# A change to a kernel

A Trainium2 kernel in raw Bass. Each change is traced through the code before it is run; then its result is given, and at the end why.

## The inputs

From the reference program:

~~~python
kernel_name = 'mk_cond_seq_d1_seqx_r2_440f1b'
~~~

The reference program's inputs, by name, type and shape:

~~~text
x: float32 [8, 512, 576]
cond_1152: float32 [8, 576]
L0_cond_qkv_w: float32 [576, 1728]
L0_cond_qkv_b: float32 [1728]
L0_cond_out_w: float32 [576, 576]
L0_cond_out_b: float32 [576]
L0_cond_w1: float32 [576, 2304]
L0_cond_b1: float32 [2304]
L0_cond_w2: float32 [2304, 576]
L0_cond_b2: float32 [576]
L0_cond_ada_w: float32 [576, 3456]
L0_cond_ada_b: float32 [3456]
~~~

## The kernel

This version passes the check below. Parts that the changes do not touch are left out, as marked.

~~~python
import concourse.bass as bass
from concourse import mybir
F32 = mybir.dt.float32
F32R = mybir.dt.float32r
ACT = mybir.ActivationFunctionType
ALU = mybir.AluOpType
AX_X = mybir.AxisListType.X
B, T, D = 8, 512, 576
H, HD = 16, 36
E = 4 * D
P = 128
EPS = 1e-6
NT = T // P
NK = 5
TAIL = D - 4 * P
DP = NK * P
NQ = 4
HQ = H // NQ
NC = 2 * D // P
QW = HQ * HD
UN = 2 * H
VW = 2 * HD + 1
MW = HD + 2
HALF = D // 2
NJ = E // P
YA = 256
YB = D - YA
T_BANK = (1, 0, 1, 0, 0)
SCALE = float(HD) ** -0.5
RAW = E
# ... lines 31 to 40 left out
def slot_writes(b, c):
    return b * 16 * (5 - c % 2) + 16 * (c // 2) + 16
class Layout:
    def __init__(self, nc, base):
        self.nc, self.at = nc, base
    def tile(self, name, shape, dtype=F32):
        n = 4
        for s in shape[1:]:
            n *= s
        t = self.nc.alloc_sbuf_tensor_at(name, shape, dtype, offset=self.at)
        self.at += (n + 31) // 32 * 32
        return t
def f32(ap):
    return ap.bitcast(F32)
# ... lines 55 to 58 left out
        for k, unit in enumerate((8, 8, 9, 10, 11)):
# ... lines 60 to 63 left out
        for c, unit in enumerate((13, 15, 18, 21, 24, 27, 30)):
            jobs[unit].append(("P", c))
        for t, unit in enumerate((19, 22, 25, 28)):
# ... lines 67 to 71 left out
def in_order(jobs):
    return [j for k in list(range(UN)) + ["flush"] for j in jobs[k]]
PROLOGUE = ([("T", k) for k in range(NK)] + [("P", c) for c in range(NC - 1)]
            + [("V", 0, t) for t in range(NT)] + [("V", 1, 0), ("V", 1, 1), ("M", 0)])
JOBS = {True: unit_jobs(True), False: unit_jobs(False)}
N_BODY = len(in_order(JOBS[True]))
# ... lines 78 to 83 stand in the diff
    def full(self, job):
        return self.first + self.jobs.index(job) + 1
    def before(self, job):
        earlier = [j for j in self.jobs[:self.jobs.index(job)] if self.bank(j) == self.bank(job)]
        return earlier[-1] if earlier else None
    def bank(self, job):
# ... lines 90 to 92 left out
def conditioned_block(nc, x, cond_t, wqk, bqk, wv, bv, wo, bo, w1, b1, w2, b2, ada_w, ada_b, out):
    base = (nc.sbuf_base + 63) // 64 * 64
    lay = Layout(nc, base)
    sem = nc.alloc_semaphore
    mods = nc.dram_tensor("mods", [6, B, D], F32, kind="Internal").ap()
    qk_scr = nc.dram_tensor("qk_scr", [B, 2, 2 * D, T], F32, kind="Internal").ap()
    x1 = nc.dram_tensor("x1", [B, T, D], F32, kind="Internal").ap()
    bias_o = nc.dram_tensor("bias_o", [D], F32, kind="Internal").ap()
    ident = lay.tile("ident", [P, P])
    stats = lay.tile("stats", [P, NT, 2, 6])
    moments = lay.tile("moments", [P, NT, 2])
# ... lines 104 to 110 stand in the diff
    bqk_sb = lay.tile("bqk_sb", [P, NC])
# ... lines 112 to 143 stand in the diff
    a_end = lay.at
    lay.at = e_at
    e_f = lay.tile("e_f", [P, 2, 2 * T])
# ... lines 147 to 183 stand in the diff
    scs = nc.alloc_psum_tensor("scs", [P, 2, 512], F32)
    y_pair = pv
    y_own = [sct[:, 0, :], sct[:, 1, :], scs[:, 0, :], scs[:, 1, :]]
    def at_psum(t, part):
        return scs[:, t % 2, :] if part == 0 else pv[t % 2][:, 0:P]
# ... lines 189 to 195 stand in the diff
    s_mod_row = sem("s_mod_row")
    s_mod_out = [sem(f"s_mod_out{i}") for i in range(2)]
    s_bo_full = sem("s_bo_full")
# ... lines 199 to 202 left out
    mm_full = sem("mm_full")
    xn_in = sem("xn_in")
    xr_in = sem("xr_in")
    modt_in = sem("modt_in")
    m2_in = sem("m2_in")
    c2_done = sem("c2_done")
    chain = sem("chain")
    scaled = sem("scaled")
    var_done = sem("var_done")
    rstd_done = sem("rstd_done")
    xhat_done = sem("xhat_done")
# ... lines 214 to 218 left out
    dense_out = [sem(f"dense_out{i}") for i in range(2)]
# ... lines 220 to 227 left out
    sct_full = sem("sct_full")
# ... lines 229 to 240 left out
    yb_done = sem("yb_done")
    r_add = sem("r_add")
    x1_out = sem("x1_out")
# ... lines 244 to 250 stand in the diff
        src = mods[section:section + 2, b, :]
        for n in range(2):
            eng.dma_start(modt[:, n, 0:4], src[n, 0:4 * P].rearrange("(k p) -> p k", p=P)).then_inc(done, 16)
        tail = src[:, 4 * P:D].rearrange("s (p o) -> p s o", o=1)
        eng.dma_start(modt[0:TAIL, :, 4:5], tail).then_inc(done, 16)
        eng.dma_start(modt[TAIL:P, :, 4:5], tail).then_inc(done, 16)
    def load_rows(eng, dst, src, done):
        eng.dma_start(dst[:, 0:4, :], src[0:4 * P, :].rearrange("(k p) n -> p k n", p=P)).then_inc(done, 16)
        eng.dma_start(dst[0:TAIL, 4, :], src[4 * P:D, :]).then_inc(done, 16)
# ... lines 260 to 265 left out
    def _(sp):
# ... lines 267 to 270 left out
        def load_stack(b, q, half, units=None):
# ... lines 272 to 279 left out
            for dst, first, parts in ((qs[par], 0, (0, 1, 0)), (ks[par], QW, (0, 0, 1))):
                at = 2 * QW * q + first + 2 * half * HD
# ... lines 282 to 285 left out
        def load_neg(count, q):
            sp.wait_ge(neg_done, count)
            for n in range(2):
                sp.dma_start(f32(qs[q % 2][3 * HD + n:3 * HD + n + 1, :, :]), f32(negmax[:, n, :])
                             ).then_inc(rows_in[q % 2], 16)
# ... lines 291 to 296 stand in the diff
        load_rows(sp, cond_sb, cond_t, s_small)
# ... lines 298 to 303 stand in the diff
        load_rows(sp, raw[0], ada_w[:, 0:D], s_ada[0])
        load_rows(sp, raw[1], ada_w[:, D:2 * D], s_ada[1])
        load_x(0, xn_in)
        for i in range(2):
            load_rows(sp, raw[2 + i], wqk[:, i * D:(i + 1) * D], s_rawk[i])
        for s in range(6):
            sp.wait_ge(s_mod_row, 2 * s + 2)
            sp.dma_start(mods[s], mod_row[:, s % 2, :]).then_inc(s_mod_out[s % 2], 16)
# ... lines 312 to 340 left out
        def body(b, has_next):
            if has_next:
                sp.wait_ge(x1_out, b * 64 + 16)
                load_x(b + 1, xn_in)
# ... lines 345 to 350 stand in the diff
            if has_next:
                sp.wait_ge(mm_full, body_uses(b, has_next).full(("T", NK - 1)))
            sp.wait_ge(x1_out, b * 64 + 16)
# ... lines 354 to 359 stand in the diff
            load_neg(b * NQ + 3, 2)
            if has_next:
                write_chunk(b + 1, 1)
            load_stack(b, 3, 1, b * UN + 8)
            if has_next:
# ... lines 365 to 370 stand in the diff
                write_chunk(b + 1, 4)
                write_chunk(b + 1, 5)
                load_stack(b + 1, 1, 0, b * UN + 24)
                load_neg(b * NQ + 5, 0)
# ... lines 375 to 380 stand in the diff
        with sp.Fori(0, B - 1) as b:
            body(b, True)
        body(B - 1, False)
# ... lines 384 to 412 stand in the diff
            sp.dma_start(c5_sb[:, :], b2.partition_broadcast(P)).then_inc(s["m5_in"], 16)
            for t in range(NT):
                sp.dma_start(xr[:, t, :], x1[b, t * P:(t + 1) * P, :]).then_inc(s["xr_in"], 16)
            if has_next:
                sp.wait_ge(s["z_done"], b * NK + NK)
                load_x1(b + 1)
            for t in range(NT):
# ... lines 420 to 426 stand in the diff
    @block.gpsimd
    def _(pool):
        def inverse_deviation(count, var_sem, done):
            pool.wait_ge(var_sem, NT * count)
            pool.tensor_tensor(rstd[:, :], moments[:, :, 1], eps_half[:, 0, :], ALU.add).then_inc(done, 1)
            pool.wait_ge(done, 2 * count - 1)
            pool.tensor_tensor(rstd[:, :], rstd[:, :], eps_half[:, 1, :], ALU.pow).then_inc(done, 1)
# ... lines 434 to 455 left out
        for i in range(2):
            pool.wait_ge(s_const, 10 + i)
            pool.memset(f32(ks[i][96:3 * HD + 2, :, :]), 1.0).then_inc(s_const, 1)
        pool.wait_ge(s_const, 12)
        pool.memset(f32(v_sb[:, :, :, VW - 1:VW]), 1.0).then_inc(s_const, 1)
        pool.sem_inc(r_add, 1)
        def body(b, has_next):
            for h in range(H):
                pool.wait_ge(pvhi_done, b * H + h + 1)
                pool.tensor_tensor(pv_lo[:, h % 2, :], pv_f[:, h % 2, :], f32(pv_hi[:, h % 2, :]), ALU.subtract
# ... lines 466 to 471 stand in the diff
                    pool.wait_ge(c2_done, b * (NT + 1) + 1)
                    pool.wait_ge(xr_in, b * 64 + 64)
                if H // 2 + 2 <= h < H // 2 + 2 + NT:
                    t = h - H // 2 - 2
                    pool.tensor_tensor(xt[:, t, 0:D], xt[:, t, 0:D], c2_sb[:, :], ALU.add).then_inc(c2_done, 1)
            for t in range(NT):
                if t == 0:
                    pool.wait_ge(c2_done, b * (NT + 1) + NT + 1)
                pool.wait_ge(yb_done, b * 2 * NT + 2 * t + 3)
                pool.tensor_tensor(xt[:, t, 0:D], xt[:, t, 0:D], resid_tmp[:, :], ALU.add).then_inc(r_add, 1)
        with pool.Fori(0, B - 1) as b:
            body(b, True)
        body(B - 1, False)
# ... lines 485 to 491 stand in the diff
            pool.wait_ge(s["c5_done"], b * (NT + 1) + 1)
            pool.wait_ge(s["xr_in"], b * 64 + 64)
            for t in range(NT):
# ... lines 495 to 501 stand in the diff
    def _(act):
        def chunk_hi(b, c, uses):
            act.wait_ge(mm_full, uses.full(("P", c)))
            act.wait_ge(dense_out[c % 2], slot_writes(b, c))
            act.activation(dense[:, c % 2, 0, :], mm[uses.bank(("P", c))][:, :], ACT.Identity,
                           bias=bqk_sb[:, c:c + 1]).then_inc(p_hi, 1)
        def v_high(half, t, uses):
            act.wait_ge(mm_full, uses.full(("V", half, t)))
            hd = H // 2
            act.activation(v_sb[:, t, half * hd:(half + 1) * hd, 0:HD],
                           mm[uses.bank(("V", half, t))][:, 0:HALF].rearrange("p (h d) -> p h d", d=HD),
                           ACT.Copy).then_inc(vhi_done, 1)
        def modulate(b, k, uses):
            act.wait_ge(mm_full, uses.full(("T", k)))
            if k == 0:
                act.wait_ge(modt_in, b * 64 + 64)
            if k >= 2:
                act.wait_ge(y_done, b * NK + k - 1)
            act.activation(y_tmp[:, k % 2, :], mm[uses.bank(("T", k))][:, :], ACT.Identity,
# ... lines 521 to 527 stand in the diff
            act.activation(dst[:, :, col:col + D], raw[2 + n % 2][:, :, :], ACT.Copy).then_inc(s_w_hi, 1)
        act.wait_ge(s_const, 9)
        act.activation(merge[:, :], merge_f[:, :], ACT.Copy).then_inc(s_const, 1)
# ... lines 531 to 537 left out
        act.wait_ge(mm_full, pro.full(("M", 0)))
        act.activation(negmax[:, 0, :], mm[pro.bank(("M", 0))][0:HQ, :], ACT.Copy).then_inc(neg_hi, 1)
        act.sem_inc(sct_free, 1)
        def head_out(b, h):
            act.wait_ge(pv_done, b * UN + 2 * h + 4)
            if h >= 2:
# ... lines 544 to 549 stand in the diff
                n = b * UN + unit
                act.wait_ge(sct_full, n + 2)
                act.wait_ge(pv_done, n + 1)
                act.activation(e_f[:, unit % 2, :].rearrange("p (k t) -> p k t", k=2), sct[:, :, :],
                               ACT.Exp, scale=SCALE).then_inc(sct_free, 1)
                for job in JOBS[has_next][unit]:
                    if job[0] == "M":
                        q = job[1]
                        act.wait_ge(mm_full, uses.full(job))
                        before = (q - 1) % NQ
                        act.wait_ge(rows_in[before % 2], b * 64 + 32 * (before // 2) + 32)
                        act.activation(negmax[:, 0, :], mm[uses.bank(job)][0:HQ, :], ACT.Copy).then_inc(neg_hi, 1)
                act.wait_ge(sct_free, n + 2)
                act.activation(e_hi[:, unit % 2, :], e_f[:, unit % 2, :], ACT.Copy).then_inc(ehi_done, 1)
                for job in JOBS[has_next][unit]:
                    if job[0] == "P":
                        chunk_hi(p_batch(uses, job[1]), job[1], uses)
                    elif job[0] == "V":
                        v_high(job[1], job[2], uses)
                    elif job[0] == "T":
# ... lines 570 to 580 stand in the diff
                for n, (lo, hi) in enumerate(((0, 4), (4, 5))):
                    act.wait_ge(x_full, b * 2 * NT + 2 * t + n + 1)
                    if t >= 2 and n == 0:
                        act.wait_ge(mm_full, uses.full(("Y", t - 2, 1)))
                    act.activation(at_hi[:, t % 2, lo:hi, :], at_psum(t, n).rearrange("p (k t) -> p k t", t=P),
                                   ACT.Copy).then_inc(at_hi_done, 1)
        with act.Fori(0, B - 1) as b:
            body(b, True)
        body(B - 1, False)
# ... lines 590 to 616 stand in the diff
                if j >= 2:
                    act.wait_ge(s["m2_done"], b * NJ + j - 1)
                act.activation(g_f[:, j % 2, :], mm[(j + 1) % 2][:, :], ACT.Gelu_apprx_tanh,
# ... lines 620 to 633 stand in the diff
    def _(dve):
        def moments_of(b, tile_in, in_sem, ch, done, t):
            if t == 0:
                dve.wait_ge(in_sem, b * 64 + 64)
            dve.bn_stats(stats[:, t, 0, :], tile_in[:, t, 0:HALF]).then_inc(ch, 1)
            dve.bn_stats(stats[:, t, 1, :], tile_in[:, t, HALF:D]).then_inc(ch, 1)
            dve.wait_ge(ch, b * 3 * NT + 3 * t + 2)
            dve.sem_inc(ch, 1)
            dve.bn_aggr(moments[:, t, :], stats[:, t, :, :]).then_inc(done, 1)
        def normalise(b, tile, rs, sc, done, t):
            if t == 0:
                dve.wait_ge(rs, b * 2 + 2)
            dve.tensor_scalar(tile[:, t, 0:D], tile[:, t, 0:D], moments[:, t, 0:1], rstd[:, t:t + 1],
                              ALU.subtract, ALU.mult).then_inc(sc, 1)
            dve.wait_ge(sc, b * NT + t + 1)
            dve.tensor_copy(tile[:, t, D:DP], tile[:, t, 4 * P:D]).then_inc(done, 1)
# ... lines 650 to 653 left out
        def chunk_low(b, c, uses):
            dve.wait_ge(p_hi, b * NC + c + 1)
            bank = uses.bank(("P", c))
# ... lines 657 to 669 left out
        def neg_low(count, q, uses):
            bank = uses.bank(("M", q))
# ... lines 672 to 694 left out
        def weights_low(n):
            dst, hi, col = ((wqk_lo, wqk_hi, 0), (wqk_lo, wqk_hi, D), (wv_lo, wv_hi, 0), (wo_lo, wo_hi, 0))[n]
# ... lines 697 to 730 left out
        def norm(b, h):
            dve.wait_ge(o_full, b * H + h + 1)
            src = pv[h % 2][:, 0:NT * 64].rearrange("p (t c) -> p t c", c=64)
            dve.reciprocal(rden[:, h % 4, :, :], src[:, :, HD:HD + 1]).then_inc(rden_done, 1)
# ... lines 735 to 740 stand in the diff
                q, u = divmod(unit, 8)
                n = b * UN + unit
                tiles = SCORE_TILES.get(u, ()) if q < 3 or has_next else ()
# ... lines 744 to 755 left out
                for job in JOBS[has_next][unit]:
# ... lines 757 to 760 left out
                    elif job[0] == "T":
# ... lines 762 to 764 left out
                if has_next:
                    for t in {2: (0,), 3: (1,), 4: (2,), 5: (3,)}.get(unit, ()):
# ... lines 767 to 780 stand in the diff
                    dve.tensor_tensor(at_lo[:, t % 2, lo:hi, :], at_psum(t, n).rearrange("p (k t) -> p k t", t=P),
                                      f32(at_hi[:, t % 2, lo:hi, :]), ALU.subtract).then_inc(at_done, 1)
            def times_m2(t):
                for half in range(2):
                    bank = uses.bank(("Y", t, half))
                    cols = slice(half * HALF, (half + 1) * HALF)
                    dve.wait_ge(mm_full, uses.full(("Y", t, half)))
# ... lines 788 to 801 left out
        with dve.Fori(0, B - 1) as b:
            body(b, True)
        body(B - 1, False)
        dve.wait_ge(yb_done, 2 * NT * B + 1)
        dve.sem_inc(a_over, 1)
# ... lines 807 to 842 stand in the diff
                dve.wait_ge(s["c5_done"], b * (NT + 1) + NT + 1)
            dve.wait_ge(s["o_add"], b * NT + t + 1)
            pair = y_pair[t // 2][:, YA * (t % 2):YA * (t % 2) + YA]
            dve.tensor_tensor(y_out[:, 0:YA], pair, m5_sb[:, 0:YA], ALU.mult).then_inc(s["yo_done"], 1)
            dve.tensor_tensor(y_out[:, YA:D], y_own[t][:, 0:YB], m5_sb[:, YA:D], ALU.mult
                              ).then_inc(s["yo_done"], 1)
            dve.wait_ge(s["yo_done"], b * 2 * NT + 2 * t + 3)
            dve.tensor_tensor(xr[:, t, :], xr[:, t, :], y_out[:, :], ALU.add).then_inc(s["o_add"], 1)
# ... lines 851 to 860 stand in the diff
            add_sums(b, 0)
            add_sums(b, 1)
            if has_next:
# ... lines 864 to 872 stand in the diff
    def _(pe):
        def bank_free(uses, job):
            b, last = uses.b, uses.before(job)
            if last is None:
                if uses.jobs is not PROLOGUE:
                    pe.wait_ge(yb_done, b * 2 * NT + 1)
# ... lines 879 to 891 left out
        def split_product(acc, w_hi, w_lo, y_h, y_l, chunks=range(NK), before=None):
            for k in chunks:
# ... lines 894 to 896 left out
                for n, (w, y) in enumerate(terms):
                    last = pe.matmul(acc, w(k), y(k), start=(k == 0 and n == 0), stop=(k == NK - 1 and n == 1))
            return last
        def project(b, c, uses, part=None):
# ... lines 901 to 906 left out
            last = split_product(mm[uses.bank(job)][:, :], lambda k: wqk_hi[:, k, cols],
# ... lines 908 to 912 left out
        def project_v(half, t, uses):
            job = ("V", half, t)
            bank = uses.bank(job)
            bank_free(uses, job)
            cols = slice(half * HALF, (half + 1) * HALF)
            toks = slice(t * P, (t + 1) * P)
# ... lines 919 to 926 left out
        def transpose_y(k, uses):
            job = ("T", k)
            bank = uses.bank(job)
# ... lines 930 to 948 left out
        for s in range(6):
            pe.wait_ge(s_ada[s % 2], 48 * (s // 2 + 1))
            for half in range(2):
                if s >= 1:
                    pe.wait_ge(s_mod_row, 2 * s - 1 + half)
                for k in range(NK):
                    rows = P if k < NK - 1 else TAIL
                    last = pe.matmul(scs[0:B, half, 0:HALF], cond_s[0:rows, k, :],
# ... lines 957 to 968 left out
        for half in range(2):
            for k in range(NK):
                rows = P if k < NK - 1 else TAIL
                last = pe.matmul(pv[half][0:1, 0:HALF], bv_sb[0:rows, k:k + 1],
# ... lines 973 to 994 left out
        def product(b, unit):
            h, pair = divmod(unit, 2)
# ... lines 997 to 999 left out
            for kk in range(2):
                for part, e in enumerate((e_hi, e_lo)):
                    last = pe.matmul(pv[h % 2][0:VW, :], v_sb[:, 2 * pair + kk, h, :],
# ... lines 1003 to 1005 left out
            last.then_inc(pv_done, 1)
        def merge_head(b, h):
            pe.wait_ge(pvlo_done, b * H + h + 1)
            for t in range(NT):
                for n, part in enumerate((pv_hi, pv_lo)):
# ... lines 1011 to 1016 stand in the diff
                q, u = divmod(unit, 8)
                h = unit // 2
# ... lines 1019 to 1028 left out
                for kk in range(2):
                    kt = 2 * (unit % 2) + kk
                    last = pe.matmul(sct[:, kk, :], ks[par][:, h % HQ, kt * P:(kt + 1) * P],
# ... lines 1032 to 1064 left out
            if has_next:
                project(b + 1, 7, uses)
            product(b, UN - 1)
# ... lines 1068 to 1073 stand in the diff
                    if t >= 2:
                        pe.wait_ge(at_done, b * 2 * NT + 2 * (t - 2) + n + 1)
                    for m, k in enumerate(chunks):
                        last = pe.transpose(at_psum(t, n)[:, m * P:(m + 1) * P], attn[:, t, k * P:(k + 1) * P],
                                            ident[:, :])
                    last.then_inc(x_full, 1)
            def output(t):
                pe.wait_ge(at_done, b * 2 * NT + 2 * t + 2)
                for half in range(2):
                    job = ("Y", t, half)
                    bank = uses.bank(job)
# ... lines 1085 to 1092 left out
                    pe.matmul(acc, at_hi[:, t % 2, 4, :], wo_hi[:, 4, cols], start=False, stop=False)
                    pe.matmul(acc, at_lo[:, t % 2, 4, :], wo_hi[:, 4, cols], start=False, stop=True
                              ).then_inc(mm_full, 1)
            pe.wait_ge(o_done, b * (H + 1) + H + 1)
            transpose_attn(0)
# ... lines 1098 to 1103 stand in the diff
                    transpose_attn(t + 2)
        with pe.Fori(0, B - 1) as b:
            body(b, True)
        body(B - 1, False)
# ... lines 1108 to 1125 stand in the diff
                pe.wait_ge(s["ztmp_done"], b * NK + (3, 5)[j])
            else:
                pe.wait_ge(s["g_done"], b * NJ + j)
            cols = slice(j * P, (j + 1) * P)
            split_product(mm[bank][:, :], lambda k: w1_hi[:, k, cols], lambda k: w1_lo[:, k, cols],
                          lambda k: z_hi[:, k, :], lambda k: z_lo[:, k, :],
                          before=(lambda k: pe.wait_ge(s["z_done"], b * NK + k + 1)) if j == 0 else None
# ... lines 1133 to 1148 stand in the diff
            up(b, 0)
            for j in range(1, NJ):
                up(b, j)
                if j < NJ - 1:
                    down(b, j - 1)
            if has_next:
                transpose_b(b + 1, 0)
                transpose_b(b + 1, 1)
            down(b, NJ - 2)
            if has_next:
                transpose_b(b + 1, 2)
                transpose_b(b + 1, 3)
# ... lines 1161 to 1169 stand in the diff
    slow.__exit__(None, None, None)
def kernel(**inputs):
# ... lines 1172 to 1187 left out
    for name, v in laid.items():
        v = _np.ascontiguousarray(v)
        arrays[f"in_{name}"] = v
        args.append(nc.dram_tensor(f"in_{name}", v.shape, _mybir.dt.from_np(v.dtype), kind="ExternalInput").ap())
    args.append(nc.dram_tensor("out_x", (B, T, D), F32, kind="ExternalOutput").ap())
# ... lines 1193 to 1195 left out
~~~

## The check

Each version is built for the chip and then run in the instruction-level simulator with its race detector on. The run must end, and the outputs must be finite and agree with the reference within bounds. A version can fail by a data race, a semaphore race, a deadlock, NaN or inf, wrong values, a read of memory that it has not written, or a refusal by the build. The simulator fills memory that was never written with NaN and refuses most reads of bytes that still belong to an earlier tile.

## Change 1, to the kernel above

~~~diff
--- before.py
+++ after.py
@@ -78,6 +78,8 @@
 assert N_BODY % 2 == 0
 SCORE_TILES = {0: (0, 1), 1: (2, 3, 4), 2: (5, 6, 7), 3: (8, 9, 10), 4: (11, 12, 13), 5: (14, 15)}
 N_SCORE = HQ * NT
+PIECE_UNITS = (7, 15, 22, 25, 28)
+PIECE_CHUNKS = (1, 5, 9, 13)
 class Uses:
     def __init__(self, first, jobs, b=0):
         self.first, self.jobs, self.b = first, jobs, b
@@ -104,7 +106,8 @@
     rstd = lay.tile("rstd", [P, NT])
     eps_half = lay.tile("eps_half", [P, 2, NT])
     modt = lay.tile("modt", [P, 2, NK])
-    phase_base = lay.at
+    b1_sb = lay.tile("b1_sb", [P, NJ])
+    small_at = lay.at
     nident = lay.tile("nident", [P, P])
     merge_f = lay.tile("merge_f", [VW, MW])
     merge = lay.tile("merge", [VW, MW], F32R)
@@ -112,32 +115,35 @@
     rowmax = lay.tile("rowmax", [P, NT, H])
     rden = lay.tile("rden", [P, 4, NT, 1])
     negmax = lay.tile("negmax", [HQ, 2, T], F32R)
+    small_end = weights_at = lay.at
     wqk_hi = lay.tile("wqk_hi", [P, NK, 2 * D], F32R)
     wqk_lo = lay.tile("wqk_lo", [P, NK - 1, 2 * D], F32R)
     wv_hi = lay.tile("wv_hi", [P, NK, D], F32R)
     wv_lo = lay.tile("wv_lo", [P, NK - 1, D], F32R)
-    wo_hi = lay.tile("wo_hi", [P, NK, D], F32R)
-    wo_lo = lay.tile("wo_lo", [P, NK - 1, D], F32R)
     y_hi = lay.tile("y_hi", [P, NK, T], F32R)
     y_lo = lay.tile("y_lo", [P, NK, T], F32R)
     y_tmp = lay.tile("y_tmp", [P, 2, T])
     dense = lay.tile("dense", [P, 2, 2, T], F32R)
+    v_at = lay.at
+    v_sb = lay.tile("v_sb", [P, NT, H, VW], F32R)
+    v_end = lay.at
+    wo_hi = lay.tile("wo_hi", [P, NK, D], F32R)
+    wo_lo = lay.tile("wo_lo", [P, NK - 1, D], F32R)
+    attn = lay.tile("attn", [P, NT, DP])
     xt = lay.tile("xt", [P, NT, DP])
-    attn = lay.tile("attn", [P, NT, DP])
     resid_tmp = lay.tile("resid_tmp", [P, D])
     c2_sb = lay.tile("c2_sb", [P, D])
     m2_sb = lay.tile("m2_sb", [P, D])
     pv_hi = lay.tile("pv_hi", [VW, 2, T], F32R)
     pv_at = lay.at
     pv_lo = lay.tile("pv_lo", [VW, 2, T], F32R)
-    pv_end = lay.at
+    stacks_at = lay.at
     lay.at = pv_at
     pv_f = lay.tile("pv_f", [VW, 2, T])
-    assert lay.at == pv_end
-    shared = lay.at
-    qs = [lay.tile(f"qs{i}", [3 * HD + 2, HQ, T], F32R) for i in range(2)]
-    ks = [lay.tile(f"ks{i}", [3 * HD + 2, HQ, T], F32R) for i in range(2)]
-    v_sb = lay.tile("v_sb", [P, NT, H, VW], F32R)
+    qs, ks = [], []
+    for i in range(2):
+        qs.append(lay.tile(f"qs{i}", [3 * HD + 2, HQ, T], F32R))
+        ks.append(lay.tile(f"ks{i}", [3 * HD + 2, HQ, T], F32R))
     e_at = lay.at
     e_lo = lay.tile("e_lo", [P, 2, 2 * T], F32R)
     e_hi = lay.tile("e_hi", [P, 2, 2 * T], F32R)
@@ -147,37 +153,52 @@
     lay.at = e_at
     at_hi = lay.tile("at_hi", [P, 2, NK, P], F32R)
     at_lo = lay.tile("at_lo", [P, 2, NK, P], F32R)
-    lay.at = shared
+    at_end = lay.at
+    lay.at = stacks_at
     raw = [lay.tile(f"raw{i}", [P, NK, D]) for i in range(4)]
     cond_sb = lay.tile("cond_sb", [P, NK, B])
     cond_e = lay.tile("cond_e", [P, NK, B])
     cond_s = lay.tile("cond_s", [P, NK, B])
-    mod_row = lay.tile("mod_row", [B, 2, D])
-    adab_sb = lay.tile("adab_sb", [B, 6, D])
     bv_sb = lay.tile("bv_sb", [P, NK])
     bo_row = lay.tile("bo_row", [1, D])
     assert lay.at <= a_end <= nc.sbuf_usable_end, (lay.at, a_end)
-    lay.at = phase_base
+    lay.at = v_at
+    mod_row = lay.tile("mod_row", [B, 2, D])
+    adab_sb = lay.tile("adab_sb", [B, 6, D])
+    assert lay.at <= v_end
+    lay.at = weights_at
     w1_hi = lay.tile("w1_hi", [P, NK, E], F32R)
     w1_lo = lay.tile("w1_lo", [P, NK - 1, E], F32R)
-    w2_hi = lay.tile("w2_hi", [P, NJ, D], F32R)
-    w2_lo = lay.tile("w2_lo", [P, NJ, D], F32R)
-    b1_sb = lay.tile("b1_sb", [P, NJ])
-    m5_sb = lay.tile("m5_sb", [P, D])
+    raw_at = lay.at
+    raw_b = lay.tile("raw_b", [P, RAW])
     c5_sb = lay.tile("c5_sb", [P, D])
-    raw_at = lay.at
+    assert lay.at <= v_at
+    lay.at = raw_at
+    xr = lay.tile("xr", [P, NT, D])
+    lay.at = v_at
+    w2_pieces = [lay.tile(f"w2_piece{m}", [P, 4, 2, D], F32R) for m in range(NJ // 4)]
+    assert w2_pieces and lay.at <= stacks_at
+    lay.at = stacks_at
+    xn = lay.tile("xn", [P, NT, DP])
+    assert lay.at <= stacks_at + (e_at - stacks_at) // 2
     z_hi = lay.tile("z_hi", [P, NK, T], F32R)
     z_lo = lay.tile("z_lo", [P, NK, T], F32R)
-    g_f = lay.tile("g_f", [P, 2, T])
+    assert lay.at <= e_at
     h_hi = lay.tile("h_hi", [P, 2, T], F32R)
     h_lo = lay.tile("h_lo", [P, 2, T], F32R)
-    xn = lay.tile("xn", [P, NT, DP])
-    xr = lay.tile("xr", [P, NT, D])
-    y_out = lay.tile("y_out", [P, D])
-    b_end = lay.at
-    lay.at = raw_at
-    raw2 = [lay.tile(f"raw2_{i}", [P, RAW]) for i in range(3)]
-    assert lay.at <= b_end <= nc.sbuf_usable_end, b_end
+    w2_last = [lay.tile(f"w2_last{i}", [P, D], F32R) for i in range(2)]
+    assert lay.at >= at_end
+    g_f = lay.tile("g_f", [P, 2, T])
+    w2_last.append(lay.tile("w2_last2", [P, D], F32R))
+    assert lay.at <= nc.sbuf_usable_end
+    lay.at = small_at
+    m5_sb = lay.tile("m5_sb", [P, D])
+    w2_last.append(lay.tile("w2_last3", [P, D], F32R))
+    assert lay.at <= small_end
+    y_out = c5_sb
+    def w2_part(j, part):
+        m, i = divmod(j, 4)
+        return w2_pieces[m][:, i, part, :] if m < len(w2_pieces) else w2_last[2 * i + part][:, :]
     mm = [nc.alloc_psum_tensor(f"mm{i}", [P, 512], F32) for i in range(2)]
     pv = [nc.alloc_psum_tensor(f"pv{i}", [P, 512], F32) for i in range(2)]
     sct = nc.alloc_psum_tensor("sct", [P, 2, 512], F32)
@@ -189,7 +210,6 @@
     s_const = sem("s_const")
     s_small = sem("s_small")
     s_ada = [sem(f"s_ada{i}") for i in range(2)]
-    s_raw = sem("s_raw")
     s_rawk = [sem(f"s_rawk{i}") for i in range(4)]
     s_cond = sem("s_cond")
     s_mod_full = sem("s_mod_full")
@@ -244,7 +264,7 @@
     sp_steps = sem("sp_steps")
     a_over = sem("a_over")
     sems_b = {n: sem("b_" + n) for n in (
-        "small w_hi w_lo mm_full xn_in xr_in modt_in m5_in chain var_done rstd_done c5_done"
+        "raw w_hi w_lo mm_full xn_in xr_in modt_in m5_in chain var_done rstd_done c5_done"
         " scaled xhat_done ztmp_done zhi_done z_done g_done hhi_done h_done m2_done yo_done"
         " o_add out").split()}
     def gather_mod(eng, section, b, done):
@@ -291,6 +311,25 @@
         def load_x(b, done):
             for t in range(NT):
                 sp.dma_start(xt[:, t, 0:D], x[b, t * P:(t + 1) * P, :]).then_inc(done, 16)
+        def load_piece(n):
+            if n > 0:
+                sp.wait_ge(sems_b["w_hi"], n)
+                sp.wait_ge(sems_b["w_lo"], n)
+            raw_in = sems_b["raw"]
+            if n < 4:
+                sp.dma_start(raw_b[:, :], w1[n * P:(n + 1) * P, :]).then_inc(raw_in, 16)
+            elif n == 4:
+                sp.dma_start(raw_b[0:TAIL, :], w1[4 * P:D, :]).then_inc(raw_in, 16)
+                sp.dma_start(raw_b[TAIL:P, :], w1[4 * P:D, :]).then_inc(raw_in, 16)
+            else:
+                j = 4 * (n - 5)
+                m = min(4, NJ - j)
+                sp.dma_start(raw_b[:, 0:m * D].rearrange("p (j n) -> p j n", n=D),
+                             w2[j * P:(j + m) * P, :].rearrange("(j p) n -> p j n", p=P)).then_inc(raw_in, 16)
+        def load_x1(b):
+            for t in range(NT):
+                sp.dma_start(xn[:, t, 0:D], x1[b, t * P:(t + 1) * P, :]).then_inc(sems_b["xn_in"], 16)
+            gather_mod(sp, 3, b, sems_b["modt_in"])
         for s in dense_out:
             sp.sem_inc(s, 16)
         sp.sem_inc(x1_out, 16)
@@ -298,6 +337,7 @@
         for s in range(6):
             sp.dma_start(adab_sb[:, s, :], ada_b[s * D:(s + 1) * D].partition_broadcast(B)).then_inc(s_small, 16)
         sp.dma_start(bqk_sb[:, :], bqk).then_inc(s_small, 16)
+        sp.dma_start(b1_sb[:, :], b1).then_inc(s_small, 16)
         sp.dma_start(bv_sb[:, 0:4], bv[0:4 * P].rearrange("(k p) -> p k", p=P)).then_inc(s_small, 16)
         sp.dma_start(bv_sb[0:TAIL, 4:5], bv[4 * P:D].rearrange("(p o) -> p o", o=1)).then_inc(s_small, 16)
         sp.dma_start(bo_row[:, :], bo.rearrange("(o n) -> o n", o=1)).then_inc(s_small, 16)
@@ -345,6 +385,10 @@
                 sp.wait_ge(y_done, b * NK + NK)
                 gather_mod(sp, 0, b + 1, modt_in)
             write_chunk(b, NC - 1)
+            if not has_next:
+                for i in range(2):
+                    sp.wait_ge(dense_out[i], slot_writes(b, NC - 1 - i) + 16)
+                load_piece(0)
             load_stack(b, 2, 0, b * UN)
             load_neg(b * NQ + 2, 1)
             load_stack(b, 2, 1, b * UN)
@@ -354,6 +398,8 @@
             load_x(b, xr_in)
             sp.dma_start(m2_sb[:, :], mods[2, b].partition_broadcast(P)).then_inc(m2_in, 16)
             sp.dma_start(c2_sb[:, :], bias_o.partition_broadcast(P)).then_inc(m2_in, 16)
+            if not has_next:
+                load_piece(1)
             load_stack(b, 3, 0, b * UN + 8)
             if has_next:
                 write_chunk(b + 1, 0)
@@ -365,6 +411,8 @@
                 write_chunk(b + 1, 2)
                 load_stack(b + 1, 0, 0, b * UN + 16)
                 write_chunk(b + 1, 3)
+            else:
+                load_piece(2)
             load_neg(b * NQ + 4, 3)
             if has_next:
                 load_stack(b + 1, 0, 1, b * UN + 16)
@@ -375,6 +423,12 @@
                 write_chunk(b + 1, 6)
                 load_stack(b + 1, 1, 1, b * UN + 24)
                 write_chunk(b + 1, 7)
+            else:
+                load_piece(3)
+                sp.wait_ge(sct_full, b * UN + 24 + 1)
+                load_x1(0)
+                for n in range(4, 7):
+                    load_piece(n)
             for t in range(NT):
                 sp.wait_ge(r_add, b * NT + t + 2)
                 sp.dma_start(x1[b, t * P:(t + 1) * P, :], xt[:, t, 0:D]).then_inc(x1_out, 16)
@@ -384,29 +438,10 @@
         sp.wait_ge(x1_out, 64 * B + 16)
         s = sems_b
         sp.wait_ge(a_over, 4)
-        sp.dma_start(b1_sb[:, :], b1).then_inc(s["small"], 16)
-        for n in range(10):
-            if n >= 3:
-                sp.wait_ge(s["w_hi"], n - 2)
-                sp.wait_ge(s["w_lo"], n - 2)
-            slot, done = raw2[n % 3], s_rawk[n % 3]
-            if n < 4:
-                sp.dma_start(slot[:, :], w1[n * P:(n + 1) * P, :]).then_inc(done, 16)
-            elif n == 4:
-                sp.dma_start(slot[0:TAIL, :], w1[4 * P:D, :]).then_inc(done, 16)
-                sp.dma_start(slot[TAIL:P, :], w1[4 * P:D, :]).then_inc(done, 16)
-            else:
-                j = 4 * (n - 5)
-                m = min(4, NJ - j)
-                sp.dma_start(slot[:, 0:m * D].rearrange("p (j n) -> p j n", n=D),
-                             w2[j * P:(j + m) * P, :].rearrange("(j p) n -> p j n", p=P)).then_inc(done, 16)
+        for n in range(7, 10):
+            load_piece(n)
         sp.wait_ge(s["w_hi"], 10)
         sp.wait_ge(s["w_lo"], 10)
-        def load_x1(b):
-            for t in range(NT):
-                sp.dma_start(xn[:, t, 0:D], x1[b, t * P:(t + 1) * P, :]).then_inc(s["xn_in"], 16)
-            gather_mod(sp, 3, b, s["modt_in"])
-        load_x1(0)
         def body_b(b, has_next):
             sp.wait_ge(s["out"], b * 64 + 16)
             sp.dma_start(m5_sb[:, :], mods[5, b].partition_broadcast(P)).then_inc(s["m5_in"], 16)
@@ -420,7 +455,8 @@
                 sp.wait_ge(s["o_add"], b * NT + t + 2)
                 sp.dma_start(out[b, t * P:(t + 1) * P, :], xr[:, t, :]).then_inc(s["out"], 16)
         sp.sem_inc(s["out"], 16)
-        with sp.Fori(0, B - 1) as b:
+        body_b(0, True)
+        with sp.Fori(1, B - 1) as b:
             body_b(b, True)
         body_b(B - 1, False)
         sp.wait_ge(s["out"], 64 * B + 16)
@@ -466,6 +502,8 @@
                                    ).then_inc(pvlo_done, 1)
                 if h == 1 and has_next:
                     inverse_deviation(b + 2, var_done, rstd_done)
+                if h == 13 and not has_next:
+                    inverse_deviation(1, sems_b["var_done"], sems_b["rstd_done"])
                 if h == H // 2 + 2:
                     pool.wait_ge(m2_in, b * 32 + 32)
                     pool.tensor_tensor(c2_sb[:, :], c2_sb[:, :], m2_sb[:, :], ALU.mult).then_inc(c2_done, 1)
@@ -485,7 +523,6 @@
         pool.wait_ge(r_add, NT * B + 1)
         pool.sem_inc(a_over, 1)
         s = sems_b
-        inverse_deviation(1, s["var_done"], s["rstd_done"])
         def body_b(b, has_next):
             pool.wait_ge(s["m5_in"], b * 32 + 32)
             pool.tensor_tensor(c5_sb[:, :], c5_sb[:, :], m5_sb[:, :], ALU.mult).then_inc(s["c5_done"], 1)
@@ -495,7 +532,8 @@
                 pool.tensor_tensor(xr[:, t, :], xr[:, t, :], c5_sb[:, :], ALU.add).then_inc(s["c5_done"], 1)
             if has_next:
                 inverse_deviation(b + 2, s["var_done"], s["rstd_done"])
-        with pool.Fori(0, B - 1) as b:
+        body_b(0, True)
+        with pool.Fori(1, B - 1) as b:
             body_b(b, True)
         body_b(B - 1, False)
     @block.scalar
@@ -521,7 +559,7 @@
                            bias=modt[:, 0, k:k + 1], scale=modt[:, 1, k:k + 1]).then_inc(ytmp_done, 1)
             act.wait_ge(ytmp_done, b * NK + k + 1)
             act.activation(y_hi[:, k, :], y_tmp[:, k % 2, :], ACT.Copy).then_inc(yhi_done, 1)
-        act.wait_ge(s_small, 48 + 96 + 64)
+        act.wait_ge(s_small, 48 + 96 + 80)
         act.activation(cond_e[:, :, :], cond_sb[:, :, :], ACT.Exp, scale=-1.0).then_inc(s_cond, 1)
         for n, (dst, col) in enumerate(((wqk_hi, 0), (wqk_hi, D), (wv_hi, 0), (wo_hi, 0))):
             act.wait_ge(s_rawk[n], 48)
@@ -544,6 +582,28 @@
                 act.wait_ge(o_full, b * H + h - 1)
             act.activation(pv_f[:, h % 2, :], pv[h % 2][0:VW, :], ACT.Copy)
             act.activation(pv_hi[:, h % 2, :], pv[h % 2][0:VW, :], ACT.Copy).then_inc(pvhi_done, 1)
+        def modulate_b(b, k, full):
+            act.wait_ge(sems_b["mm_full"], full)
+            if k == 0:
+                act.wait_ge(sems_b["modt_in"], b * 64 + 64)
+            if k >= 2:
+                act.wait_ge(sems_b["z_done"], b * NK + k - 1)
+            elif not (isinstance(b, int) and b == 0):
+                act.wait_ge(sems_b["h_done"], b * NJ + k - 1)
+            act.activation(g_f[:, k % 2, :], mm[T_BANK[k]][:, :], ACT.Identity, bias=modt[:, 0, k:k + 1],
+                           scale=modt[:, 1, k:k + 1]).then_inc(sems_b["ztmp_done"], 1)
+            act.wait_ge(sems_b["ztmp_done"], b * NK + k + 1)
+            act.activation(z_hi[:, k, :], g_f[:, k % 2, :], ACT.Copy).then_inc(sems_b["zhi_done"], 1)
+        def piece_high(n):
+            act.wait_ge(sems_b["raw"], 16 * (n + 1 + (n >= 4)))
+            if n < 5:
+                act.activation(w1_hi[:, n, :], raw_b[:, :], ACT.Copy).then_inc(sems_b["w_hi"], 1)
+            elif n < 9:
+                act.activation(w2_pieces[n - 5][:, :, 0, :], raw_b[:, :].rearrange("p (j n) -> p j n", n=D),
+                               ACT.Copy).then_inc(sems_b["w_hi"], 1)
+            else:
+                act.activation(w2_part(NJ - 2, 0), raw_b[:, 0:D], ACT.Copy)
+                act.activation(w2_part(NJ - 1, 0), raw_b[:, D:2 * D], ACT.Copy).then_inc(sems_b["w_hi"], 1)
         def body(b, has_next):
             uses = body_uses(b, has_next)
             for unit in range(UN):
@@ -570,11 +630,17 @@
                         modulate(b + 1, job[1], uses)
                 if unit % 2 == 0 and unit >= 2:
                     head_out(b, unit // 2 - 1)
+                if not has_next and unit in PIECE_UNITS:
+                    piece_high(PIECE_UNITS.index(unit))
             if has_next:
                 chunk_hi(b + 1, 7, uses)
             head_out(b, H - 1)
             if has_next:
                 v_high(1, 0, uses)
+            else:
+                for k in range(NK):
+                    modulate_b(0, k, k + 1)
+                piece_high(5)
             for t in range(NT):
                 if t == 2 and has_next:
                     v_high(1, 1, uses)
@@ -590,27 +656,6 @@
         act.wait_ge(at_hi_done, 2 * NT * B)
         act.sem_inc(a_over, 1)
         s = sems_b
-        for n in range(10):
-            act.wait_ge(s_rawk[n % 3], 48 + 16 * (n // 3 + 1) + (16 if n % 3 == 1 and n >= 4 else 0))
-            if n < 5:
-                dst, src = w1_hi[:, n, :], raw2[n % 3][:, :]
-            else:
-                j = 4 * (n - 5)
-                m = min(4, NJ - j)
-                dst, src = w2_hi[:, j:j + m, :], raw2[n % 3][:, 0:m * D].rearrange("p (j n) -> p j n", n=D)
-            act.activation(dst, src, ACT.Copy).then_inc(s["w_hi"], 1)
-        def modulate_b(b, k, full):
-            act.wait_ge(s["mm_full"], full)
-            if k == 0:
-                act.wait_ge(s["modt_in"], b * 64 + 64)
-            if k >= 2:
-                act.wait_ge(s["z_done"], b * NK + k - 1)
-            elif not (isinstance(b, int) and b == 0):
-                act.wait_ge(s["h_done"], b * NJ + k - 1)
-            act.activation(g_f[:, k % 2, :], mm[T_BANK[k]][:, :], ACT.Identity, bias=modt[:, 0, k:k + 1],
-                           scale=modt[:, 1, k:k + 1]).then_inc(s["ztmp_done"], 1)
-            act.wait_ge(s["ztmp_done"], b * NK + k + 1)
-            act.activation(z_hi[:, k, :], g_f[:, k % 2, :], ACT.Copy).then_inc(s["zhi_done"], 1)
         def body_b(b, has_next):
             for j in range(NJ):
                 act.wait_ge(s["mm_full"], b * (NK + NJ) + NK + j + 1)
@@ -620,14 +665,16 @@
                                bias=b1_sb[:, j:j + 1]).then_inc(s["g_done"], 1)
                 act.wait_ge(s["g_done"], b * NJ + j + 2)
                 act.activation(h_hi[:, j % 2, :], g_f[:, j % 2, :], ACT.Copy).then_inc(s["hhi_done"], 1)
+                if isinstance(b, int) and b == 0 and j in PIECE_CHUNKS:
+                    piece_high(6 + PIECE_CHUNKS.index(j))
             if has_next:
                 for k in range(NK):
                     modulate_b(b + 1, k, (b + 1) * (NK + NJ) + k + 1)
         act.sem_inc(s["g_done"], 1)
-        act.wait_ge(s["small"], 16)
-        for k in range(NK):
-            modulate_b(0, k, k + 1)
-        with act.Fori(0, B - 1) as b:
+        act.wait_ge(a_over, 4)
+        act.wait_ge(x1_out, 64 * B + 16)
+        body_b(0, True)
+        with act.Fori(1, B - 1) as b:
             body_b(b, True)
         body_b(B - 1, False)
     @block.vector
@@ -735,6 +782,31 @@
             dve.wait_ge(rden_done, b * H + h + 1)
             dve.tensor_tensor(attn[:, :, h * HD:(h + 1) * HD], src[:, :, 0:HD],
                               rden[:, h % 4, :, :].to_broadcast([P, NT, HD]), ALU.mult).then_inc(o_done, 1)
+        def piece_low(n):
+            dve.wait_ge(sems_b["w_hi"], n + 1)
+            if n < 4:
+                dve.tensor_tensor(w1_lo[:, n, :], raw_b[:, :], f32(w1_hi[:, n, :]), ALU.subtract
+                                  ).then_inc(sems_b["w_lo"], 1)
+            elif n == 4:
+                dve.tensor_tensor(w1_hi[TAIL:P, 4, :], raw_b[TAIL:P, :], f32(w1_hi[TAIL:P, 4, :]),
+                                  ALU.subtract).then_inc(sems_b["w_lo"], 1)
+            elif n < 9:
+                w = w2_pieces[n - 5]
+                dve.tensor_tensor(w[:, :, 1, :], raw_b[:, :].rearrange("p (j n) -> p j n", n=D),
+                                  f32(w[:, :, 0, :]), ALU.subtract).then_inc(sems_b["w_lo"], 1)
+            else:
+                for i in range(2):
+                    last = dve.tensor_tensor(w2_part(NJ - 2 + i, 1), raw_b[:, i * D:(i + 1) * D],
+                                             f32(w2_part(NJ - 2 + i, 0)), ALU.subtract)
+                last.then_inc(sems_b["w_lo"], 1)
+        def moments_b(b, t):
+            moments_of(b, xn, sems_b["xn_in"], sems_b["chain"], sems_b["var_done"], t)
+        def normalise_b(b, t):
+            normalise(b, xn, sems_b["rstd_done"], sems_b["scaled"], sems_b["xhat_done"], t)
+        def z_low(b, k):
+            dve.wait_ge(sems_b["zhi_done"], b * NK + k + 1)
+            dve.tensor_tensor(z_lo[:, k, :], g_f[:, k % 2, :], f32(z_hi[:, k, :]), ALU.subtract
+                              ).then_inc(sems_b["z_done"], 1)
         def body(b, has_next):
             uses = body_uses(b, has_next)
             for unit in range(UN):
@@ -767,14 +839,26 @@
                         moments_of(b + 1, xt, xn_in, chain, var_done, t)
                     for t in {6: (0, 1), 7: (2, 3)}.get(unit, ()):
                         normalise(b + 1, xt, rstd_done, scaled, xhat_done, t)
+                else:
+                    if unit in PIECE_UNITS:
+                        piece_low(PIECE_UNITS.index(unit))
+                    for t in {26: (0, 1), 27: (2, 3)}.get(unit, ()):
+                        moments_b(0, t)
+                    for t in {29: (0, 1), 30: (2, 3)}.get(unit, ()):
+                        normalise_b(0, t)
             if has_next:
                 chunk_low(b + 1, 7, uses)
             norm(b, H - 2)
             if has_next:
                 v_low(1, 0, uses)
+            else:
+                for k in range(NK):
+                    z_low(0, k)
             norm(b, H - 1)
             dve.wait_ge(o_done, b * (H + 1) + H)
             dve.tensor_copy(attn[:, :, D:DP], attn[:, :, 4 * P:D]).then_inc(o_done, 1)
+            if not has_next:
+                piece_low(5)
             def transposed_low(t):
                 for n, (lo, hi) in enumerate(((0, 4), (4, 5))):
                     dve.wait_ge(at_hi_done, b * 2 * NT + 2 * t + n + 1)
@@ -807,36 +891,10 @@
         s = sems_b
         dve.sem_inc(s["yo_done"], 1)
         dve.sem_inc(s["o_add"], 1)
-        for n in range(10):
-            dve.wait_ge(s["w_hi"], n + 1)
-            r = raw2[n % 3]
-            if n < 4:
-                dve.tensor_tensor(w1_lo[:, n, :], r[:, :], f32(w1_hi[:, n, :]), ALU.subtract).then_inc(s["w_lo"], 1)
-            elif n == 4:
-                dve.tensor_tensor(w1_hi[TAIL:P, 4, :], r[TAIL:P, :], f32(w1_hi[TAIL:P, 4, :]),
-                                  ALU.subtract).then_inc(s["w_lo"], 1)
-            else:
-                j = 4 * (n - 5)
-                m = min(4, NJ - j)
-                dve.tensor_tensor(w2_lo[:, j:j + m, :], r[:, 0:m * D].rearrange("p (j n) -> p j n", n=D),
-                                  f32(w2_hi[:, j:j + m, :]), ALU.subtract).then_inc(s["w_lo"], 1)
-        def norm_b(b, first):
-            if first:
-                for t in range(NT):
-                    moments_of(b, xn, s["xn_in"], s["chain"], s["var_done"], t)
-            else:
-                for t in range(NT):
-                    normalise(b, xn, s["rstd_done"], s["scaled"], s["xhat_done"], t)
-        norm_b(0, True)
-        norm_b(0, False)
         def hidden_low(b, j):
             dve.wait_ge(s["hhi_done"], b * NJ + j + 1)
             dve.tensor_tensor(h_lo[:, j % 2, :], g_f[:, j % 2, :], f32(h_hi[:, j % 2, :]), ALU.subtract
                               ).then_inc(s["h_done"], 1)
-        def z_low(b, k):
-            dve.wait_ge(s["zhi_done"], b * NK + k + 1)
-            dve.tensor_tensor(z_lo[:, k, :], g_f[:, k % 2, :], f32(z_hi[:, k, :]), ALU.subtract
-                              ).then_inc(s["z_done"], 1)
         def add_sums(b, t):
             if t == 0:
                 dve.wait_ge(s["m2_done"], b * NJ + NJ)
@@ -851,10 +909,14 @@
         def body_b(b, has_next):
             for j in range(NJ):
                 hidden_low(b, j)
-                if has_next and j == 6:
-                    norm_b(b + 1, True)
-                if has_next and j == 8:
-                    norm_b(b + 1, False)
+                if isinstance(b, int) and b == 0 and j in PIECE_CHUNKS:
+                    piece_low(6 + PIECE_CHUNKS.index(j))
+                if has_next and j in (6, 7):
+                    for t in (2 * j - 12, 2 * j - 11):
+                        moments_b(b + 1, t)
+                if has_next and j in (10, 11):
+                    for t in (2 * j - 20, 2 * j - 19):
+                        normalise_b(b + 1, t)
             if has_next:
                 for k in range(4):
                     z_low(b + 1, k)
@@ -864,9 +926,8 @@
                 z_low(b + 1, 4)
             add_sums(b, 2)
             add_sums(b, 3)
-        for k in range(NK):
-            z_low(0, k)
-        with dve.Fori(0, B - 1) as b:
+        body_b(0, True)
+        with dve.Fori(1, B - 1) as b:
             body_b(b, True)
         body_b(B - 1, False)
     @block.tensor
@@ -1011,6 +1072,17 @@
                     last = pe.matmul(pv[h % 2][:, 64 * t:64 * t + MW], part[:, h % 2, t * P:(t + 1) * P],
                                      merge[:, :], start=(n == 0), stop=(n == 1))
             last.then_inc(o_full, 1)
+        def transpose_b(b, k):
+            bank = T_BANK[k]
+            if k == 0:
+                pe.wait_ge(sems_b["xhat_done"], b * NT + NT)
+            if k >= 2:
+                pe.wait_ge(sems_b["ztmp_done"], b * NK + (1, 2, 4)[k - 2])
+            elif not (isinstance(b, int) and b == 0):
+                pe.wait_ge(sems_b["g_done"], b * NJ + k)
+            for t in range(NT):
+                last = pe.transpose(mm[bank][:, t * P:(t + 1) * P], xn[:, t, k * P:(k + 1) * P], ident[:, :])
+            last.then_inc(sems_b["mm_full"], 1)
         def body(b, has_next):
             uses = body_uses(b, has_next)
             for unit in range(UN):
@@ -1068,6 +1140,9 @@
             merge_head(b, H - 2)
             if has_next:
                 project_v(1, 0, uses)
+            else:
+                for k in range(NK):
+                    transpose_b(0, k)
             merge_head(b, H - 1)
             def transpose_attn(t):
                 for n, chunks in enumerate((range(4), (4,))):
@@ -1098,6 +1173,8 @@
             transpose_attn(1)
             if has_next:
                 project_v(1, 1, uses)
+            if not has_next:
+                pe.wait_ge(sems_b["ztmp_done"], NK)
             for t in range(NT):
                 output(t)
                 if t + 2 < NT:
@@ -1108,18 +1185,6 @@
         pe.wait_ge(mm_full, len(PROLOGUE) + N_BODY * (B - 1) + len(in_order(JOBS[False])))
         pe.sem_inc(a_over, 1)
         s = sems_b
-        pe.wait_ge(s["w_lo"], 10)
-        def transpose_b(b, k):
-            bank = T_BANK[k]
-            if k == 0:
-                pe.wait_ge(s["xhat_done"], b * NT + NT)
-            if k >= 2:
-                pe.wait_ge(s["ztmp_done"], b * NK + (1, 2, 4)[k - 2])
-            elif not (isinstance(b, int) and b == 0):
-                pe.wait_ge(s["g_done"], b * NJ + k)
-            for t in range(NT):
-                last = pe.transpose(mm[bank][:, t * P:(t + 1) * P], xn[:, t, k * P:(k + 1) * P], ident[:, :])
-            last.then_inc(s["mm_full"], 1)
         def up(b, j):
             bank = (j + 1) % 2
             if j < 2:
@@ -1133,16 +1198,18 @@
                           ).then_inc(s["mm_full"], 1)
         def down(b, j):
             pe.wait_ge(s["h_done"], b * NJ + j + 1)
+            if isinstance(b, int) and b == 0 and j % 4 == 0:
+                pe.wait_ge(s["w_lo"], 6 + j // 4)
             if j == 0:
                 pe.wait_ge(s["yo_done"], b * 2 * NT + 1)
             for t in range(NT):
                 toks = slice(t * P, (t + 1) * P)
                 pair = y_pair[t // 2][:, YA * (t % 2):YA * (t % 2) + YA]
-                for n, (lhs, rhs) in enumerate(((h_hi, w2_hi), (h_hi, w2_lo), (h_lo, w2_hi))):
-                    pe.matmul(pair, lhs[:, j % 2, toks], rhs[:, j, 0:YA],
+                for n, (lhs, rhs) in enumerate(((h_hi, 0), (h_hi, 1), (h_lo, 0))):
+                    pe.matmul(pair, lhs[:, j % 2, toks], w2_part(j, rhs)[:, 0:YA],
                               start=(j == 0 and n == 0 and t % 2 == 0), stop=(j == NJ - 1 and n == 2),
                               skip_group_check=True)
-                    last = pe.matmul(y_own[t][:, 0:YB], lhs[:, j % 2, toks], rhs[:, j, YA:D],
+                    last = pe.matmul(y_own[t][:, 0:YB], lhs[:, j % 2, toks], w2_part(j, rhs)[:, YA:D],
                                      start=(j == 0 and n == 0), stop=(j == NJ - 1 and n == 2))
             return last.then_inc(s["m2_done"], 1)
         def body_b(b, has_next):
@@ -1161,9 +1228,10 @@
             down(b, NJ - 1)
             if has_next:
                 transpose_b(b + 1, 4)
-        for k in range(NK):
-            transpose_b(0, k)
-        with pe.Fori(0, B - 1) as b:
+        pe.wait_ge(yb_done, 2 * NT * B + 1)
+        pe.wait_ge(s["w_lo"], 5)
+        body_b(0, True)
+        with pe.Fori(1, B - 1) as b:
             body_b(b, True)
         body_b(B - 1, False)
     block.__exit__(None, None, None)
~~~

### Trace

1. Hunks in order.
 - Constants: `PIECE_UNITS`, `PIECE_CHUNKS`.
 - Layout: `b1_sb` becomes resident. `w1_*`, `raw_b`, `c5_sb` and `xr` lie over the QKV weights, `y_*` and `dense`. `w2_pieces` lie over `v_sb`..`pv_*`. `xn` and `z_*` lie over the stacks. `h_*`, `w2_last` and `g_f` lie at `e_at`, from 2048 bytes below it on. `m5_sb` lies in the small area. `mod_row` and `adab_sb` lie over `v_sb`. `y_out = c5_sb`.
 - Semaphores: `s_raw` and b's `small` go; b's `raw` comes.
 - SP: `load_piece`, `load_x1` and the `b1` load move; pieces 0-6 and `load_x1(0)` go into the last attention body, pieces 7-9 after `a_over`.
 - Pool: the first `inverse_deviation` moves to h == 13.
 - ACT: `modulate_b`, `piece_high`, the `s_small` wait, and new waits before `body_b(0)`.
 - DVE: `piece_low`, `moments_b`, `normalise_b` and `z_low` move earlier; next-batch moments at j 6, 7 and normalise at j 10, 11.
 - PE: `transpose_b(0, k)` in the last body, `w_lo` waits in `down`, `w2_part`.

2. Space, in bytes per partition. Resident 512+192+32+32+32+64+96 = 960. Small area: 512+160+160+64+256+64+4096 = 5312. `weights_at` to `v_at`: 23040+18432+11520+9216+10240+10240+4096+8192 = 94976. `v_at` to `stacks_at`: 18688+11520+9216+10240+10240+6912+8192 = 75008. The stacks take 32768, so `e_at` is base+209024. From 2048 bytes below it, `h_*` 8192, two `w2_last` 4608, `g_f` 4096 and one `w2_last` 2304 give 226176. The old phase b ended at 864+82944+82944+96+4608+54528 = 225984. SBUF has 229376 bytes active, and the old end already lies past a 16 KiB carveout, so none of that size is taken here. The new end fits under 229376 if the base is at most 3200; `sbuf_usable_end` is not printed. The other asserts hold: 92160+2304 ≤ 94976; 4×18432 = 73728 ≤ 75008; 18432 ≤ 18688; 4608 ≤ 5312; 10240 ≤ 16384; 30720 ≤ 32768; 10752 ≥ 10240; prologue 48896 ≤ 49152.

3. Does `raw_b` (82944..92160 of the weights area) hit `dense` while it is being stored? SP waits `dense_out[i] >= slot_writes(b, NC-1-i) + 16`: for c = 8, b·80+96, the base 16 plus five stores a batch; for c = 7, b·64+80, the base plus four. Both slots are drained, and full DMA counts mean that the stores have finished. `y_tmp` was consumed before those chunks existed.

4. The `raw` counts: pieces 0..3 give 16..64, piece 4 adds two DMAs to 96, piece 5 gives 112, piece 9 gives 176. `16 * (n + 1 + (n >= 4))` yields the same. Each load waits `w_hi` and `w_lo` at n, so loads never overlap in `raw_b`.

5. Can pieces in the last attention body block SP against ACT or DVE? Piece 1 waits for unit 7, whose q0 stack and negmax rows SP issued earlier, as it did the q1 stack that units 0..5 score. Piece 2 waits for unit 15; `load_neg(b*NQ+3, 2)` precedes it. Piece 3 waits for unit 22, and unit 24's negmax rows are loaded before it. Piece 6 waits for piece 5 in the flush, which needs none of SP's later x1 stores. This stretch advances.

6. Is `xn` loaded over live stacks? It spans `qs0` and `ks0`, last read by units 16..23. ACT's `wait_ge(sct_full, n + 2)` for unit n fits a count that starts at 1, so `sct_full >= b*UN + 25` means 24 units are scored. Its source x1[0] is complete under the `x1_out` wait with b·64+16.

7. Flush buffers. `g_f` (10752..14848 from `e_at`) meets only `e_hi` (8192..16384). `modulate_b` waits on b's `mm_full`, which PE raises after `product(b, UN-1)`. `z_*` overwrite scored stacks; `piece_high(5)` writes 9216 bytes inside `v_sb`, after the same product. `at_hi` and `at_lo` end at 10240, clear of `g_f`.

8. Banks for the early transposes: 1,0,1,0,0. k = 2 waits `ztmp_done` 1, k = 3 waits 2, k = 4 waits 4, each the reader of that bank's previous contents. PE waits `ztmp_done` NK before the outputs. The two-slot `g_f` is guarded by `z_done >= k-1`. DVE reaches `z_low` after `norm(b, H-2)`, whose merge PE issues before the transposes.

9. `s_small`: one more DMA, and the ACT wait rises by 16 to 224. Other waits on it, if any, are in left-out lines.

10. Now phase b, batch 0. SP's order after `a_over` is: `load_piece(7)`, waiting `w_lo >= 7`; `load_piece(8)`, waiting `w_lo >= 8`; `load_piece(9)`, waiting `w_lo >= 9`; `wait_ge(s["w_hi"], 10)` and `wait_ge(s["w_lo"], 10)`; then `body_b(0, True)`. Only inside that body, after the m5, c5 and xr loads, stands `load_x1(b + 1)`, that is `load_x1(1)`.

11. DVE's order in `body_b(0, True)`: j = 0; j = 1, `piece_low(6)`, w_lo = 7; j = 2..4; j = 5, `piece_low(7)`, w_lo = 8; j = 6, `hidden_low`, then `if has_next and j in (6, 7)` calls `moments_b(1, 0)`. That is `moments_of` with b = 1 and t = 0: `dve.wait_ge(in_sem, b * 64 + 64)`, so `xn_in >= 128`.

12. Who brings b's `xn_in` to 128? Its only increments are in `load_x1`, 64 a call. `load_x1(0)` in the last attention body gives 64. The next 64 come from `load_x1(1)`.

13. Does SP get there while DVE stands at j = 6? w_lo is 8, so SP loads piece 8 and then stops in `load_piece(9)` at `wait_ge(sems_b["w_lo"], 9)`. That increment is `piece_low(8)`, which `PIECE_CHUNKS = (1, 5, 9, 13)` puts at j = 9, after the wait at j = 6 on DVE's in-order queue. The last one, `piece_low(9)`, is at j = 13. DVE waits for SP's load, and SP waits for DVE's later subtraction. In the old code `w_lo` reached 10 before any batch began, so this cycle is new.

14. Could another engine break it? ACT adds only to `w_hi`; `w_lo` rises only in `piece_low`. The others follow: `down` needs `h_done` for chunk 7, so PE and ACT stop within a few chunks. The j = 10 normalise closes a second loop: `rstd_done` 4 comes from Pool after `m5_in` and `xr_in`, which also wait for w_lo = 10.

15. Remaining: pieces 6-9 overwrite `wo`, attn, `xt` and `pv`; ACT waits `a_over` 4 and `x1_out` 64·B+16 first, and DVE follows through `w_hi`. `down` waits `w_lo >= 6 + j // 4`: j = 16 waits for 10, matching the last piece.

16. Weighing: the printed lines show no earlier race or bad value; the space margin in step 2 is the only other doubt. The cycle in steps 10-13 is met on every schedule in batch 0 of phase b. The forecast is a deadlock, with DVE on `xn_in` 128 and SP on `w_lo` 9.

Verdict before the run: it deadlocks (chance of passing: 3 in 100).

### Result

The version deadlocked.

~~~text
DeadlockException: Deadlock detected!
simulate(): machine quiescent with 43 timeline(s) still parked — deadlock:
  core 0 I-1194: parked on SemWait { wait: SyncWait { sync_type: semaphore, id: 173, ant_name: Some("b_m5_in"), wait_mode: sem_ge_imm, wait_value: Some(32), wait_reg: None }, receive_overhead_ns: 35 }
  core 0 I-2228: parked on SemWait { wait: SyncWait { sync_type: semaphore, id: 169, ant_name: Some("b_mm_full"), wait_mode: sem_ge_imm, wait_value: Some(15), wait_reg: None }, receive_overhead_ns: 4 }
  core 0 I-3895: parked on SemWait { wait: SyncWait { sync_type: semaphore, id: 170, ant_name: Some("b_xn_in"), wait_mode: sem_ge_imm, wait_value: Some(128), wait_reg: None }, receive_overhead_ns: 7 }
  core 0 I-7118: parked on SemWait { wait: SyncWait { sync_type: semaphore, id: 185, ant_name: Some("b_h_done"), wait_mode: sem_ge_imm, wait_value: Some(8), wait_reg: None }, receive_overhead_ns: 29 }
[cut]
~~~

## Trying a fix

Steps 10-13 found this cycle: `b_xn_in` 128 is DVE's `moments_b(1, 0)` at j = 6, and `b_m5_in` 32 is Pool, behind SP's `w_lo` waits. Step 14's second loop also needs `w_lo` 10. Finishing all pieces before j = 6 serves both, while `xr` still waits for `raw_b`.

~~~diff
--- before.py
+++ after.py
@@ -80,5 +80,5 @@
 N_SCORE = HQ * NT
 PIECE_UNITS = (7, 15, 22, 25, 28)
-PIECE_CHUNKS = (1, 5, 9, 13)
+PIECE_CHUNKS = (1, 2, 3, 4)
 class Uses:
     def __init__(self, first, jobs, b=0):
~~~

`w_lo` now reaches 10 at j = 4, so SP can load m5, c5, `xr` and `xn` while DVE goes on to j = 6, and Pool can raise `rstd_done` before j = 10. Each piece needs only its load and the preceding piece's subtraction. `raw` counts and space are unchanged, and the waits in `down` are met earlier. The risk is a race or wrong value in later code that the deadlock hid. Chance of passing: 88 in 100.

The patched version passed the check.

The pass confirms that the patch cures the fault, `xn_in` loop and second loop together; it was not run on a chip. The splitting of pieces 7 to 9 is no longer spread over chunks 5 to 13. Moving batch 1's moments and normalise past j = 13 in trip 0 is an untested alternative. "Each piece needs only its load and the preceding piece's subtraction" leaves out queue order: each split also follows its chunk's GELU. In `down` only the waits at j = 8, 12 and 16 are met earlier. The phrase "behind SP's `w_lo` waits" leaves out the `w_hi` waits that stand in front of them.

## Why change 1 failed

The deciding rule comes from the code: each queue meets its waits in program order, and every increment that the parked waits of the cycle still need stands behind another of them. The old kernel had `w_lo` at 10 before any batch, which protected the next-batch waits. A chip would hang too; the Trainium skill's page "Debugging Trainium Hangs" lists an unsatisfiable set of semaphore waits as a cause.

The trace in hindsight. The forecast was right, by the real cause; steps 10 to 12 hold and, with one slip in step 13, decided it. Step 13 says that SP "stops in `load_piece(9)` at `wait_ge(sems_b["w_lo"], 9)`", and step 16 repeats "SP on `w_lo` 9". `load_piece` waits `w_hi` first, and `piece_high(8)` runs at ACT's j = 9, where ACT is still parked, so `w_hi` is 8 and SP halts at `w_hi` 9. In the messages ACT is parked on `b_mm_full` 15, which is `up` of chunk 9, and PE on `b_h_done` 8, which is DVE's chunk 7. The cycle that halted the run therefore goes from DVE to SP to ACT to PE and back to DVE, so ACT and PE are links in it and not only followers, as step 14 has them. The wait for `w_lo` 9 behind it would close a cycle as well. The second loop of step 14 is real in the code, though the first run stops before it; the patched version closes it as well, since `w_lo` reaches 10 at j = 4. The first run got past the build, settling the space doubt of step 2, and the passing run shows no fault from the `s_small` waits that step 9 left open. Steps 1 and 15 are inexact about `w2_last`: its fourth tile lies in the small area, not at `e_at`, and piece 9 fills the `w2_last` tiles, so of pieces 6 to 9 only 6 to 8 overwrite `wo`, `attn`, `xt` and `pv`. The slips in steps 1 and 15 do not touch the cycle.

To carry over. When setup loads are spread into the first trip of a loop, list for each engine the next-batch waits in that trip, and check that the producer's loads do not stand behind setup steps that can finish only after those waits.
